# A change to a kernel

A Trainium2 kernel in raw Bass. Each change is traced through the code before it is run; then its result is given, and at the end why.

## The inputs

The reference program's inputs, by name, type and shape:

~~~text
L0_attn_video: float32 [8, 512, 128]
L0_attn_Wq: float32 [128, 128]
L0_attn_bq: float32 [128]
L0_attn_Wk: float32 [128, 128]
L0_attn_bk: float32 [128]
L0_attn_Wv: float32 [128, 128]
L0_attn_bv: float32 [128]
L0_attn_Wo: float32 [128, 128]
L0_attn_bo: float32 [128]
L0_attn_proj: float32 [32, 8]
L0_attn_W1: float32 [512, 128]
L0_attn_b1: float32 [512]
L0_attn_W2: float32 [128, 512]
L0_attn_b2: float32 [128]
L0_attn_g2: float32 [128]
L0_attn_be2: float32 [128]
L0_attn_g3: float32 [128]
L0_attn_be3: float32 [128]
L0_ffn_gate_W: float32 [8, 128]
L0_ffn_gate_b: float32 [8]
L0_ffn_wi_W: float32 [512, 128]
L0_ffn_wi_b: float32 [512]
L0_ffn_wo_W: float32 [128, 512]
L0_ffn_wo_b: float32 [128]
L0_ffn_lora_A: float32 [8, 4, 128]
L0_ffn_lora_B: float32 [8, 512, 4]
L0_c: float32 [8, 128]
L0_wmod: float32 [128, 768]
L1_attn_wq: float32 [128, 1024]
L1_attn_wk: float32 [128, 1024]
L1_attn_wv: float32 [128, 1024]
L1_attn_wo: float32 [1024, 128]
L1_attn_W1: float32 [16, 64, 64]
L1_attn_b1: float32 [16, 1, 64]
L1_attn_theta: float32 [16, 64, 1]
L1_attn_theta_bias: float32 [16, 1, 1]
L1_attn_alpha: float32 [64]
L1_attn_gamma: float32 [16, 1, 64]
L1_attn_beta: float32 [16, 1, 64]
L1_ffn_W_r: float32 [128, 128]
L1_ffn_W_k: float32 [128, 128]
L1_ffn_W_v: float32 [128, 128]
L1_ffn_mu_r: float32 [128]
L1_ffn_mu_k: float32 [128]
L1_c: float32 [8, 128]
L1_wmod: float32 [128, 768]
~~~

## The kernel

This version passes the check below. Parts that the changes do not touch are left out, as marked.

~~~python
from contextlib import ExitStack
import numpy as np
import concourse.bass as bass
from concourse import mybir
F32 = mybir.dt.float32
BF16 = mybir.dt.bfloat16
ALU = mybir.AluOpType
ACT = mybir.ActivationFunctionType
AX = mybir.AxisListType.X
B, N, D = 8, 512, 128
PAIRS = B // 2
T = N // 128
H0, DH, M = 16, 8, 32
FEAT = H0 * M
G = FEAT // 128
FF = 512
NF = FF // 128
E, R = 8, 4
GA = E + 2 * E * R
H, HD, K = 16, 64, 64
NJ = N // K
HW = H * HD
HP = H // 2
HH = H // 2
HALF = HH * HD
C = HD + 1
EPS_K, LN_EPS, TTT_EPS = 1e-4, 1e-5, 1e-6
NORM = DH ** -0.25
ROOT_HD = 8.0
def views(spec):
    where, at = {}, 0
    for name, width in spec:
        where[name] = (at, width)
        at += width
    return where, at
PACKS = {
# ... lines 37 to 41 left out
    "attn2": [("ctx_mask", 128), ("wo0", D), ("w1", FF), ("w2", NF * D)],
    "expert": [("gate_a", GA), ("wi", FF), ("wof", NF * D), ("lora_b", FF // 2), ("first", E)],
    "ttt": [("wk1", HW), ("wq1", HW), ("w_r", D), ("w_kf", D), ("w_vf", D)],
    "rows": [("bv", D), ("bo", D), ("b2", D), ("g3", D), ("be3", D), ("wo_b", D), ("gate_b", E), ("theta_bias", H)],
    "gam_bet_rows": [("gamma", HW), ("beta", HW)],
}
def shape_constants():
    head_of_dim = np.arange(D) // DH
    head_of_feat = np.arange(FEAT) // M
    same = (head_of_dim[:, None] == head_of_feat[None, :]).astype(np.float32)
    return {
        "ident": np.eye(128, dtype=np.float32),
        "proj_mask": same * np.float32(NORM),
        "ctx_mask": (np.arange(128)[:, None] % M // DH == np.arange(128)[None, :] // M).astype(np.float32),
        "half_square": (head_of_dim[:, None] == np.arange(H0)[None, :]).astype(np.float32) * np.float32(0.5 * NORM * NORM),
        "first": np.tile(np.arange(E, 0, -1, dtype=np.float32)[None, :], (128, 1)),
        "token_rate": np.tile(1.0 / np.arange(1, K + 1, dtype=np.float32), 2)[:, None].astype(np.float32),
    }
# ... lines 60 to 62 left out
SLOTS = 2 * NJ
ORDERS = {
# ... lines 65 to 78 left out
            "qaewvodfqfewdefwmmfoommmmmmppp"),
    "DVE": ("111110001001001100111010110010001111000011011000r0011azbca0z0bca1ez1yazbecy0bc0a1zee1yay0bcz1bcaze11yebaycz111bc00aze1"
            "bce000ayz10bcy1az0bec0yazembcyamz000b0caezye1101ba1cyezbceay0001yzebc011ymey11mmr10m01amzbac0z0bca1ez1bcaezy1bcyaemz0a"
            "1ye0zbcy10bcae11zybc111eaz1bc00ayz1beca1z000ybec0yaez0bce0yazymmbmcaz000e0bc0ayez1100b1ycea1zbcya1mze0ybc0mey11ey111r0"
            "mm01azambc0z0mbcea1z1bcayez0bc0yaez1ea1yzbcy1b0em11aczbcayez111b1c00aezy1bce0001yaz0byca0zbec0ayezmmybcmaze000byc0ae11"
            "z01bcya1mze1bcyaez000b11cyme0eyy11rmmazbcazmbcamzebaczyebcayzebmyaczeybcazebcayzebcayzemmbcayzebcayzebcayzebcayzebcayz"
            "emmbcayzebcyeayzbceymeymmmmmmm"),
    "POOL": ("zzzyyzzyyzzyyzzoyzyozyoozyzyzyzyozoyyyoozzzyzyzyyzzyozozyzyyzoyzozyyzyzyzyyyoooozzzyzyzyyzzyzozyoyzyzoyzoyzyzyzyzyooyy"
             "ozozzzyyzyzyzyzoyzyzooyzzyyzoyzyzoyyzyyooo"),
}
BANKS = ("0123456710234567314607321456073562071435620714356207143562071435620714356270143562701435674567456745747546754565746546"
         "4576454756547654765476546755645745465465657657467567547547547564765674564756476547547645754764567546745764576547654765"
         "4767546674567545674657465476476475675475746756745674567465746746754764756476464765476756475675745674564756756745674567"
         "4574546747647564745765464567465465465465476476457465746574675474756457654754765765765765457654654654764756746546746574"
         "6574654654675467476546764576457645745657457547546746746747654767564576576746574656754754756475647567475647547656476574"
         "6746746576457645745674564574765746574657457654675674657657456745674576475467546574657654574675746564574674676547654657"
         "6547654765476457576546754567547546475765456547564757467546547645674765746547645764576457464574574645674567647564745745"
         "67547546576576454654564756456456745")
PER_TOKEN = {"v": SLOTS, "z": SLOTS, "w": SLOTS, "y": SLOTS, "0": N_STEPS, "1": N_STEPS, "r": 1, "p": 1, "s": 2, "k": SLOTS, "l": SLOTS, "a": SLOTS, "b": SLOTS, "c": SLOTS, "d": SLOTS,
             "q": SLOTS, "e": SLOTS, "f": SLOTS, "o": NJ, "m": 2 * N_MIX}
WARM = {
    "hT1_0": 4, "kb0_0": 4, "den0_0": 4, "f100_0": 4, "h2T1_0": 8, "umT1_0": 8, "f210_0": 4, "f200_0": 4, "h3T0_0": 2, "kT_17": 4, "kT_33": 4, "o6_3": 8, "zq_63": 4, "r_6": 4, "h4_7": 16, "key_7": 8,
}
def turns(engine):
    taken = dict.fromkeys(PER_TOKEN, 0)
    for what in ORDERS[engine]:
        pair, step = divmod(taken[what], PER_TOKEN[what])
        taken[what] += 1
        yield what, pair, step
    assert all(n in (0, PAIRS * PER_TOKEN[what]) for what, n in taken.items()), taken
PER_BATCH = [f"ln{n}_{what}" for n in range(1, 6) for what in ("var", "std", "hat")]
PER_BATCH += ["k_max_ready", "k_stab_ready", "k_shifted", "k_exp", "q_exp", "x_layer0"]
PER_PAIR = [
    "x_moved", "dve_step", "rate_sig", "w_started",
    "w_ready", "z_squared", "z_var", "z_std", "scale_ready", "g_hat", "grad_base", "grad_ready", "k_scaled", "dw_done",
    "zq_squared", "zq_inv", "zq_ready", "att_step", "zq_var", "zq_std", "ln6_var", "ln6_std", "ln6_hat", "mix_ready", "key_ready", "x_ttt", "x_final",
]
def build(nc, a, out):
    with ExitStack() as ctx:
        def sb(name, shape, dtype=F32):
            return ctx.enter_context(nc.sbuf_tensor(name, shape, dtype))
        def new_sem(name):
            return ctx.enter_context(nc.semaphore(name))
        ps = ctx.enter_context(nc.psum_tensor("ps", [128, 8, 512], F32))
        bank = [ps[:, i, :] for i in range(8)]
        tile = {n: sb(f"pack_{n}", [128, views(PACKS[n])[1]]) for n in ("cols", "attn", "attn2", "expert", "ttt", "rows")}
        def part(pack, name):
            at, width = views(PACKS[pack])[0][name]
            return tile[pack][:, at:at + width]
        cT = tile["cols"][:, 0:2 * B].rearrange("p (l b) -> p l b", l=2)
        b_q0, b_k0, g2, be2, mu_r, mu_k, alpha, token_rate, b_1, b_i, betaT, gammaT = (
            part("cols", n) for n in ("bq", "bk", "g2", "be2", "mu_r", "mu_k", "alpha", "token_rate", "b1", "bi", "beta", "gamma"))
        ident, w_q0, w_k0, w_v0, half_square, proj_bd = (part("attn", n) for n in ("ident", "wq", "wk", "wv", "half_square", "proj"))
        w_o0, w_1 = (part("attn2", n) for n in ("wo0", "w1"))
        ctx_mask = part("attn2", "ctx_mask")
        w_2 = part("attn2", "w2").rearrange("p (f d) -> p f d", f=NF)
        w_ga, w_i, lora_b, first = (part("expert", n) for n in ("gate_a", "wi", "lora_b", "first"))
        w_of = part("expert", "wof").rearrange("p (f d) -> p f d", f=NF)
        w_k1, w_q1, w_r, w_kf, w_vf = (part("ttt", n) for n in ("wk1", "wq1", "w_r", "w_kf", "w_vf"))
# ... lines 138 to 152 left out
        g_ab0 = sb("g_ab0", [128, 2, 2, D])
        g_att, g_mix = sb("g_att", [128, 2, D]), sb("g_mix", [128, D])
        gg3 = sb("gg3", [128, 2, 2, D])
        x = sb("x", [128, 2, T, D])
        L = []
# ... lines 158 to 174 left out
        xc_pair = sb("xc", [128, 2, NJ, D])
# ... lines 176 to 195 left out
        stats6, mv6 = sb("stats6", [128, 4, 6]), sb("mv6", [128, 4, 2])
        std6, inv6 = sb("std6", [128, 4]), sb("inv6", [128, 4])
        hat6, h4, diff = sb("hat6", [128, 4, D]), sb("h4", [128, 4, 2, K]), sb("diff", [128, 4, 2, K])
        mix_r, mix_k = sb("mix_r", [128, 512]), sb("mix_k", [128, 512])
        h4_last = sb("h4_last", [128, 2])
        h4_flat, diff_flat = (t[:, :, :, :].rearrange("p j b t -> p (j b t)") for t in (h4, diff))
        kact = hat6[:, :, :].rearrange("p j d -> p (j d)")
        r_sb = h4_flat
# ... lines 204 to 221 left out
        S = {n: new_sem(n) for n in names}
        x_loaded = [new_sem(f"x_loaded_{u}") for u in range(2)]
        out_stored = new_sem("out_stored")
# ... lines 225 to 237 left out
        def loaded(eng, name):
            eng.wait_ge(loaded_sem[name], 16 * len(loads[name]))
        LEVELS = HD.bit_length() - 1
        N_LAYER0_SET = 4
        N_POOL_SET = N_LAYER0_SET + 4 * 4 + 4 + 1 + 1 + 2 * (4 + 1 + 4) + 1 + 4 + LEVELS + LEVELS + 1 + 4 + 4 + 8
        x_dram = a["x"].rearrange("b t p d -> b p t d")
        out_dram = out.rearrange("b (j t) d -> b t j d", t=K)
        fills = {}
        block = ctx.enter_context(nc.Block())
        def chunk(p, j):
            return h3_pair[:, p % 2, j, :, :].rearrange("p b t -> p (b t)")
        def slot_of(p, s):
            return (p, s, s // 2, s % 2, SLOTS * p + s, slice(HH * (s % 2), HH * (s % 2 + 1)), slice(HALF * (s % 2), HALF * (s % 2 + 1)))
        @block.tensor
        def _(pe):
# ... lines 253 to 255 left out
            def begin(name):
                b = int(BANKS[ring[0]])
                ring[0] += 1
                if count[b]:
                    pe.wait_ge(S[f"drained_{b}"], count[b])
                count[b] += 1
                for _ in range(WARM.get(name, 0)):
                    mm(bank[b], ident_bf[:, :], ident_bf[:, :].unsqueeze(1).broadcast_to([128, 4, 128]), start=True, stop=True)
                fills[name] = (b, count[b])
                return b
            def end(ins, b):
                ins.then_inc(S[f"filled_{b}"], 1)
            def ready(name):
                b, n = fills[name]
                pe.wait_ge(S[f"drained_{b}"], n)
            loaded(pe, "mod")
            pe.wait_ge(dve_set, 1)
            for n in range(12):
                last = mm(bank[7][:, n * B:(n + 1) * B], s_wmod[:, n * D:(n + 1) * D], s_sig[:, n // 6, :], start=True, stop=True)
            last.then_inc(pe_set, 1)
            loaded(pe, "attn")
            pe.wait_ge(pool_set, N_LAYER0_SET)
            def transposed_hat(name, p, u, sem):
                b = begin(f"{name}{u}_{p}")
                for t in range(T):
                    pe.wait_ge(S[f"{sem}_{u}"], T * p + t + 1)
                    last = nc.tensor.transpose(bank[b][:, t * 128:(t + 1) * 128], L[u]["hat"][:, t, :], ident[:, :])
                end(last, b)
            def layer0(p, step, u):
# ... lines 285 to 301 left out
                elif step in (Q_SHIFT, K_MAX):
                    name, src = ("xq", "qT") if step == Q_SHIFT else ("xk", "kT")
                    if p == 0:
                        pe.wait_ge(dve_set, 3)
                    ready(f"{src}{u}_{p}")
                    if step == Q_SHIFT:
# ... lines 308 to 320 left out
                elif step == STABLE:
                    b = begin(f"kmT{u}_{p}")
                    pe.wait_ge(S[f"k_max_ready_{u}"], p + 1)
                    end(nc.tensor.transpose(bank[b][0:H0, 0:128], l["kmx"][:, :], ident[:, :]), b)
                elif step == Q_FEATURES:
                    pe.wait_ge(S[f"q_exp_{u}"], T * (p + 1))
                    for g in range(G):
                        b = begin(f"fq{u}{g}_{p}")
# ... lines 329 to 336 left out
                elif step == K_SHIFT:
                    b = begin(f"kb{u}_{p}")
                    pe.wait_ge(S[f"k_stab_ready_{u}"], p + 1)
                    mm(bank[b][:, 0:T * H0], ones[0:H0, :], l["sd"][:, :].unsqueeze(1).broadcast_to([H0, T, H0]), start=True, stop=False)
                    for t in range(T):
                        last = mm(bank[b][:, t * H0:(t + 1) * H0], l["k2"][:, t * 128:(t + 1) * 128], half_square[:, :], start=False, stop=(t == T - 1))
                    end(last, b)
                elif step == CONTEXT:
                    loaded(pe, "attn2")
                    pe.wait_ge(S[f"k_exp_{u}"], T * (p + 1))
                    ready(f"v{u}_{p}")
                    b = begin(f"ctx{u}_{p}")
# ... lines 349 to 437 left out
            def turned(name, src, wait):
                b = begin(name)
                wait()
                for g in range(4):
                    last = nc.tensor.transpose(bank[b][:, g * 128:(g + 1) * 128], src[:, g * 128:(g + 1) * 128], ident[:, :])
                end(last, b)
            def predict(b, src, f):
                for h in range(HH * f, HH * (f + 1)):
                    for c in range(2):
                        last = mm(bank[b][64 * c:64 * c + 64, (h % HH) * HD:(h % HH + 1) * HD],
                                  src[:, h, 64 * c:64 * c + 64], w_sb[:, f, c, h % HH, :], start=True, stop=True)
                end(last, b)
            def gate_row(b, p, k, n):
                for c in range(2):
                    last = mm(bank[b][64 * c:64 * c + 64, 0:D], mod_all[:, k, 2 * p + c:2 * p + c + 1].broadcast_to([128, 64]), ident,
                              start=True, stop=True)
                end(last, b)
            def start_state(f):
                for n in (2 * f, 2 * f + 1):
                    if count[n]:
                        pe.wait_ge(S[f"drained_{n}"], count[n])
                    last = mm(bank[n][0:C, :], ident[0:C, 0:C], w_first[:, f, :, :].rearrange("c h d -> c (h d)"),
                              start=True, stop=True, skip_group_check=True)
                last.then_inc(S["w_started"], 1)
            def start(p):
                for u in range(2):
                    ready(f"h3T{u}_{p}")
                b = begin(f"rate_{p}")
                for j in range(NJ):
                    last = mm(bank[b][:, j * H:(j + 1) * H], chunk(p, j), w_theta[:, :], start=True, stop=True)
                end(last, b)
                gate_row(begin(f"g_att_{p}"), p, 8, 0)
            def composed():
                loaded(pe, "compose")
                b = begin("compose")
                for g in range(HP):
                    mm(bank[b][:, 0:D], s_wqT[:, g, :], s_wo[:, g, :], start=(g == 0), stop=(g == HP - 1))
                for g in range(HP):
                    last = mm(bank[b][:, D:2 * D], betaT[:, g:g + 1].broadcast_to([128, 128]), s_wo[:, g, :], start=(g == 0), stop=(g == HP - 1))
                end(last, b)
            def slot(what, p, s):
# ... lines 479 to 487 left out
                elif what == "a":
                    b = begin(f"z_{g}")
                    pe.wait_ge(S["w_ready"], (SLOTS + 2) * p + s + 1)
                    ready(f"kT_{g}")
                    predict(b, kT1, f)
# ... lines 493 to 496 left out
                elif what == "d":
                    pe.wait_ge(S["k_scaled"], g + 1)
                    pe.wait_ge(S["grad_ready"], g + 1)
                    for h in range(HH):
                        for c in range(2):
# ... lines 502 to 509 left out
                elif what == "e":
                    b = begin(f"zq_{g}")
                    pe.wait_ge(S["w_ready"], (SLOTS + 2) * p + s + 3)
                    ready(f"qT_{g}")
                    predict(b, qT1, f)
                elif what == "f":
                    turned(f"zT_{g}", zq_hat[:, cols], lambda: pe.wait_ge(S["zq_ready"], g + 1))
            def attended(p, j):
                b = begin(f"o{j}_{p}")
                if p == 0 and j == 0:
                    ready("compose")
                for f in range(2):
                    ready(f"zT_{SLOTS * p + 2 * j + f}")
                mm(bank[b][:, 0:D], chunk(p, j), w_qo[:, :], start=True, stop=False)
                for g in range(HP):
                    last = mm(bank[b][:, 0:D], zT[:, g, :], g_wo[:, g, :], start=False, stop=(g == HP - 1))
                end(last, b)
            def mixing(p, step):
                half, step = divmod(step, N_MIX)
                n = 2 * p + half
                if step == MIX_STATS and half == 0:
                    gate_row(begin(f"g_mix_{p}"), p, 11, 0)
                elif step == MIX_NORM:
                    b = begin(f"h4_{n}")
                    pe.wait_ge(S["ln6_hat"], n + 1)
                    for t in range(4):
                        last = nc.tensor.transpose(bank[b][:, t * 128:(t + 1) * 128], hat6[:, t, :], ident[:, :])
                    end(last, b)
                elif step == MIX_IN:
                    pe.wait_ge(S["mix_ready"], 2 * n + 2)
                    b = begin(f"key_{n}")
                    end(mm(bank[b], w_kf[:, :], mix_k[:, :], start=True, stop=True), b)
                    b = begin(f"r_{n}")
                    for t in range(4):
                        last = mm(bank[b][:, t * D:(t + 1) * D], mix_r[:, t * 128:(t + 1) * 128], w_r[:, :], start=True, stop=True)
                    end(last, b)
                elif step == MIX_OUT:
                    b = begin(f"val_{n}")
                    pe.wait_ge(S["key_ready"], n + 1)
                    for t in range(4):
                        last = mm(bank[b][:, t * D:(t + 1) * D], kact[:, t * 128:(t + 1) * 128], w_vf[:, :], start=True, stop=True)
                    end(last, b)
            layer1_set = False
            for what, p, step in turns("PE"):
                if what in "01":
                    layer0(p, step, int(what))
                    continue
                if not layer1_set:
                    loaded(pe, "ttt")
                    pe.wait_ge(pool_set, N_POOL_SET)
                    layer1_set = True
                if what == "r":
                    start(p)
                elif what == "p":
                    if p == 0:
                        composed()
                elif what == "s":
                    if p == 0:
                        start_state(step)
                elif what == "o":
                    attended(p, step)
                elif what == "m":
                    mixing(p, step)
                else:
                    slot(what, p, step)
        def filled(eng, name):
            b, n = fills[name]
            eng.wait_ge(S[f"filled_{b}"], n)
            return bank[b]
        def drained(name):
            return S[f"drained_{fills[name][0]}"]
        def ready(eng, name):
            b, n = fills[name]
            eng.wait_ge(S[f"drained_{b}"], n)
        @block.scalar
        def _(act):
            loaded(act, "mod")
            nc.scalar.activation(s_sig[:, :, :], cT, ACT.Sigmoid).then_inc(act_set, 1)
            def root(name, src, dst, u=None, scale=1.0, eps=LN_EPS):
                key = name if u is None else f"{name}_{u}"
                nc.scalar.activation(dst, src, ACT.Sqrt, bias=eps, scale=scale).then_inc(S[key], 1)
            for u in range(2):
# ... lines 592 to 596 left out
            def modulated(name, dst, shift, scl_):
                src = filled(act, name)
                nc.scalar.activation(dst, src, ACT.Identity, bias=shift, scale=scl_)\
                   .then_inc(drained(name), 1)
            def layer0(p, step, u):
# ... lines 602 to 636 left out
                elif step == ATTEND:
                    src = filled(act, f"den{u}_{p}")
                    nc.scalar.copy(l["y"][:, :, :].rearrange("p t d -> p (t d)"), src).then_inc(drained(f"den{u}_{p}"), 1)
                    filled(act, f"num{u}_{p}")
                    nc.scalar.copy(l["numT"], bank[fills[f"num{u}_{p}"][0]]).then_inc(drained(f"num{u}_{p}"), 1)
                elif step == LN2:
                    modulated(f"x1T{u}_{p}", l["kT"][:, :], be2[:, :], g2[:, :])
# ... lines 644 to 665 left out
            def state0(f):
                first = w_first[:, f, :, :].rearrange("p h d -> p (h d)").unsqueeze(1).broadcast_to([C, 2, HALF])
                nc.scalar.copy(ps[0:C, 2 * f:2 * f + 2, :], first)
                nc.scalar.copy(w_sb[:, f, :, :, :].rearrange("p b h d -> p b (h d)"), first).then_inc(S["w_ready"], 1)
            def state(f):
                nc.scalar.copy(w_sb[:, f, :, :, :].rearrange("p b h d -> p (b h d)"),
                               ps[0:C, 2 * f:2 * f + 2, :].rearrange("p a c -> p (a c)")).then_inc(S["w_ready"], 1)
            def split_heads(key, dst, f):
                src = filled(act, key).rearrange("p (g t) -> p g t", g=4)
                d = dst[0:HD, HH * f:HH * (f + 1), :].rearrange("p (g e) t -> p g e t", e=2)
                nc.scalar.copy(d[:, :, 0, :], src[0:HD])
                nc.scalar.copy(d[:, :, 1, :], src[HD:128]).then_inc(drained(key), 1)
            def start(p):
                ready(act, f"rate_{p}")
                nc.scalar.activation(eta[:, :, :], eta[:, :, :], ACT.Sigmoid).then_inc(S["rate_sig"], 1)
                src = filled(act, f"g_att_{p}")
                if p >= 2:
                    act.wait_ge(S["x_ttt"], NJ * (p - 1))
                nc.scalar.copy(g_att[:, p % 2, :], src[:, 0:D]).then_inc(drained(f"g_att_{p}"), 1)
            def composed():
                src = filled(act, "compose")
                nc.scalar.copy(w_qo[:, :], src[:, 0:D])
                nc.scalar.copy(bc_out1[:, :], src[:, D:2 * D]).then_inc(drained("compose"), 1)
            def slot(what, p, s):
# ... lines 690 to 710 left out
                elif what == "e":
                    src = filled(act, f"zq_{g}")
                    if g:
                        act.wait_ge(S["zq_var"], g)
                    nc.scalar.activation(sqq, src, ACT.Square).then_inc(S["zq_squared"], 1)
                    nc.scalar.copy(zq_hat[:, cols], src).then_inc(drained(f"zq_{g}"), 1)
                elif what == "w":
                    act.wait_ge(S["zq_var"], g + 1)
                    nc.scalar.activation(qstd[:, hs], qsum[:, hs], ACT.Sqrt, bias=TTT_EPS, scale=1.0 / HD).then_inc(S["zq_std"], 1)
                elif what == "f":
                    src = filled(act, f"zT_{g}")
                    nc.scalar.copy(zT[:, 4 * f:4 * f + 4, :].rearrange("p g t -> p (g t)"), src).then_inc(drained(f"zT_{g}"), 1)
            def attended(p, j):
                src = filled(act, f"o{j}_{p}")
                if NJ * p + j >= 2:
                    act.wait_ge(S["x_ttt"], NJ * p + j - 1)
                nc.scalar.copy(att1[:, j % 2, :], src[:, 0:D]).then_inc(drained(f"o{j}_{p}"), 1)
            def mixing(p, step):
                half, step = divmod(step, N_MIX)
                n = 2 * p + half
                if step == MIX_STATS:
                    act.wait_ge(S["ln6_var"], n + 1)
                    nc.scalar.activation(std6[:, :], mv6[:, :, 1], ACT.Sqrt, bias=LN_EPS).then_inc(S["ln6_std"], 1)
                    if half == 0:
                        src = filled(act, f"g_mix_{p}")
                        nc.scalar.copy(g_mix[:, :], src[:, 0:D]).then_inc(drained(f"g_mix_{p}"), 1)
                elif step == MIX_NORM:
                    src = filled(act, f"h4_{n}").rearrange("p (j b t) -> p j b t", j=4, b=2)
                    nc.scalar.activation(h4[:, :, 0, :], src[:, :, 0, :], ACT.Identity,
                                         bias=mod_all[:, 9, 2 * p:2 * p + 1], scale=mod_all[:, 10, 2 * p:2 * p + 1])
                    nc.scalar.activation(h4[:, :, 1, :], src[:, :, 1, :], ACT.Identity,
                                         bias=mod_all[:, 9, 2 * p + 1:2 * p + 2], scale=mod_all[:, 10, 2 * p + 1:2 * p + 2]).then_inc(drained(f"h4_{n}"), 1)
                elif step == MIX_IN:
                    src = filled(act, f"key_{n}")
                    nc.scalar.activation(kact, src, ACT.Relu).then_inc(drained(f"key_{n}"), 1)
                    ready(act, f"key_{n}")
                    nc.scalar.activation(kact, kact, ACT.Square).then_inc(S["key_ready"], 1)
                    src = filled(act, f"r_{n}")
                    nc.scalar.activation(r_sb, src, ACT.Sigmoid).then_inc(drained(f"r_{n}"), 1)
            for what, p, step in turns("ACT"):
                if what in "01":
                    layer0(p, step, int(what))
                elif what == "r":
                    start(p)
                elif what == "p":
                    if p == 0:
                        composed()
                elif what == "s":
                    if p == 0:
                        act.wait_ge(S["w_started"], step + 1)
                        state(step)
                    else:
                        act.wait_ge(S["dw_done"], SLOTS * p - 1 + step)
                        filled(act, f"zq_{SLOTS * p - 2 + step}")
                        state0(step)
                elif what == "o":
                    attended(p, step)
                elif what == "m":
                    mixing(p, step)
                else:
                    slot(what, p, step)
        @block.vector
        def _(dve):
            V = nc.vector
            steps = [0]
            def counted(ins, sem):
                steps[0] += 1
                ins.then_inc(sem, 1)
                return steps[0]
            set_steps = [0]
            def link0(ins):
                set_steps[0] += 1
                ins.then_inc(set_step, 1)
                dve.wait_ge(set_step, set_steps[0])
            def go_on(ins):
                return counted(ins, S["dve_step"])
            def settled(n):
                dve.wait_ge(S["dve_step"], n)
            def link(ins):
                settled(go_on(ins))
            def over(ap, n):
                return ap.unsqueeze(1).broadcast_to([128, n, D])
            def norm_stats(name, u, src):
                l = L[u]
                for t in range(T):
                    n = go_on(V.bn_stats(l["stats"][:, t, :], src[:, t, :]))
                settled(n)
                for t in range(T):
                    last = V.bn_aggr(l["mv"][:, t, :], l["stats"][:, t, :])
                last.then_inc(S[f"{name}_var_{u}"], 1)
            def norm_apply(name, p, u, src):
                l = L[u]
                dve.wait_ge(S[f"{name}_std_{u}"], p + 1)
                link(V.reciprocal(l["inv"][:, :], l["std"][:, :]))
                for t in range(T):
                    V.tensor_scalar(l["hat"][:, t, :], src[:, t, :], l["mv"][:, t, 0:1], l["inv"][:, t:t + 1],
                                    ALU.subtract, ALU.mult).then_inc(S[f"{name}_hat_{u}"], 1)
            def add_row(name, p, u, row):
                src = filled(dve, f"{name}{u}_{p}").rearrange("p (t d) -> p t d", t=T)
                V.tensor_tensor(L[u]["y"][:, :, :], src, over(row[:, :], T), ALU.add).then_inc(drained(f"{name}{u}_{p}"), 1)
                ready(dve, f"{name}{u}_{p}")
            loaded(dve, "mod")
# ... lines 813 to 840 left out
            def layer0(p, step, u):
# ... lines 842 to 850 left out
                elif step == QKV:
                    src = filled(dve, f"v{u}_{p}").rearrange("p (t d) -> p t d", t=T)
                    V.tensor_tensor(l["v"][:, :, :], src, over(bc_v0[:, :], T), ALU.add).then_inc(drained(f"v{u}_{p}"), 1)
                    ready(dve, f"gates{u}_{p}")
                    V.tensor_tensor(gg3[:, u, 0, :], g_ab0[:, u, 0, :], bc_g3[:, :], ALU.mult)
# ... lines 856 to 883 left out
                elif step == K_SHIFT:
                    shift = filled(dve, f"kb{u}_{p}")[:, 0:T * H0].rearrange("p (t g h) -> p t g h", t=T, g=G)
                    for t in range(T):
                        e = l["ek"][:, t, :, 0:128].rearrange("p g (h m) -> p g h m", m=M)
                        off = shift[:, t].unsqueeze(3).broadcast_to([128, G, H0 // G, M])
                        if t < T - 1:
                            V.tensor_tensor(e, e, off, ALU.subtract).then_inc(S[f"k_shifted_{u}"], 1)
                        else:
                            V.tensor_tensor(e, e, off, ALU.subtract).then_inc(drained(f"kb{u}_{p}"), 1)
                elif step == CONTEXT:
                    loaded(dve, "attn2")
# ... lines 895 to 947 left out
                elif step == EXPERT2:
                    src = filled(dve, f"y3{u}_{p}").rearrange("p (t d) -> p t d", t=T)
                    V.tensor_tensor(l["y"][:, :, :], src, over(g_ab0[:, u, 1, :], T), ALU.mult).then_inc(drained(f"y3{u}_{p}"), 1)
                    ready(dve, f"y3{u}_{p}")
                    settled(biased[u])
                    V.tensor_tensor(x[:, u, :, :], x[:, u, :, :], l["y"][:, :, :], ALU.add).then_inc(S[f"x_layer0_{u}"], 1)
                    dve.wait_ge(S[f"x_layer0_{u}"], p + 1)
# ... lines 955 to 957 left out
            def heads(ap):
                return ap.rearrange("p (h d) -> p h d", h=HH)
            def per_head(ap):
                return ap.unsqueeze(2).broadcast_to([ap.shape[0], HH, HD])
            half_way = [0, 0]
            def slot(what, p, s):
# ... lines 964 to 967 left out
                elif what == "z":
                    dve.wait_ge(S["z_std"], g + 1)
                    link(V.reciprocal(zinv[:, hs], zstd[:, hs]))
                    V.tensor_tensor(heads(zhat[:, cols]), heads(filled(dve, f"z_{g}")), per_head(zinv[:, hs]), ALU.mult).then_inc(drained(f"z_{g}"), 1)
                    V.tensor_tensor(scl[:, hs], zinv[:, hs], eta[:, j, hs], ALU.mult).then_inc(S["scale_ready"], 1)
                elif what == "b":
# ... lines 974 to 976 left out
                    ready(dve, f"z_{g}")
                    half_way[0] = go_on(V.tensor_tensor(tmp[:, :], gbase[:, cols], zhat[:, cols], ALU.mult))
                    half_way[1] = go_on(V.tensor_reduce(c12[:, f, 0, :], heads(gbase[:, cols]), AX, ALU.add))
                elif what == "c":
                    settled(half_way[0])
                    summed = go_on(V.tensor_reduce(c12[:, f, 1, :], heads(tmp[:, :]), AX, ALU.add))
                    settled(half_way[1])
                    V.scalar_tensor_tensor(heads(gbase[:, cols]), per_head(c12[:, f, 0, :]), -1.0 / HD, heads(gbase[:, cols]), ALU.mult, ALU.add).then_inc(S["grad_base"], 1)
                    settled(summed)
                    link(V.tensor_tensor(heads(tmp[:, :]), heads(zhat[:, cols]), per_head(c12[:, f, 1, :]), ALU.mult))
                    dve.wait_ge(S["grad_base"], g + 1)
                    if g:
                        dve.wait_ge(S["dw_done"], g)
                    V.tensor_tensor(grad[:, :, :], heads(gbase[:, cols]), heads(tmp[:, :]), ALU.subtract).then_inc(S["grad_ready"], 1)
                elif what == "e":
                    dve.wait_ge(S["zq_squared"], g + 1)
                    V.tensor_reduce(qsum[:, hs], heads(sqq), AX, ALU.add).then_inc(S["zq_var"], 1)
                elif what == "y":
                    dve.wait_ge(S["zq_std"], g + 1)
                    V.reciprocal(qinv[:, hs], qstd[:, hs]).then_inc(S["zq_inv"], 1)
            def start(p):
                if p == 0:
                    dve.wait_ge(pool_set, N_POOL_SET)
                src = filled(dve, f"rate_{p}")[:, 0:NJ * H].rearrange("p (j h) -> p j h", j=NJ)
                V.tensor_tensor(eta[:, :, :], src, bc_tb[:, :].unsqueeze(1).broadcast_to([128, NJ, H]), ALU.add).then_inc(drained(f"rate_{p}"), 1)
                dve.wait_ge(S["rate_sig"], p + 1)
                link(V.tensor_scalar(eta[:, :, :], eta[:, :, :], rate[:, :], None, ALU.mult))
            def mixing(p, step):
                half, step = divmod(step, N_MIX)
                n = 2 * p + half
                xh = xc_pair[:, p % 2, 4 * half:4 * half + 4, :]
                if step == MIX_STATS:
                    dve.wait_ge(S["x_ttt"], NJ * p + 4 * half + 4)
                    for j in range(4):
                        k = go_on(V.bn_stats(stats6[:, j, :], xh[:, j, :]))
                    settled(k)
                    for j in range(4):
                        last = V.bn_aggr(mv6[:, j, :], stats6[:, j, :])
                    last.then_inc(S["ln6_var"], 1)
                elif step == MIX_NORM:
                    dve.wait_ge(S["ln6_std"], n + 1)
                    link(V.reciprocal(inv6[:, :], std6[:, :]))
                    for j in range(4):
                        last = V.tensor_scalar(hat6[:, j, :], xh[:, j, :], mv6[:, j, 0:1], inv6[:, j:j + 1], ALU.subtract, ALU.mult)
                    last.then_inc(S["ln6_hat"], 1)
                elif step == MIX_SHIFT:
                    ready(dve, f"h4_{n}")
                    V.tensor_tensor(diff[:, :, :, 1:K], h4[:, :, :, 1:K], h4[:, :, :, 0:K - 1], ALU.subtract)
                    V.tensor_tensor(diff[:, 1:4, :, 0], h4[:, 1:4, :, 0], h4[:, 0:3, :, K - 1], ALU.subtract)
                    if half == 0:
                        V.tensor_copy(diff[:, 0, :, 0], h4[:, 0, :, 0])
                        link(V.tensor_copy(h4_last[:, :], h4[:, 3, :, K - 1]))
                    else:
                        link(V.tensor_tensor(diff[:, 0, :, 0], h4[:, 0, :, 0], h4_last[:, :], ALU.subtract))
                    V.scalar_tensor_tensor(mix_k[:, :], diff_flat, mu_k[:, :], h4_flat, ALU.mult, ALU.add).then_inc(S["mix_ready"], 1)
                    V.scalar_tensor_tensor(mix_r[:, :], diff_flat, mu_r[:, :], h4_flat, ALU.mult, ALU.add).then_inc(S["mix_ready"], 1)
                elif step == MIX_OUT:
                    dve.wait_ge(S["mix_ready"], 2 * n + 2)
                    ready(dve, f"r_{n}")
                    V.tensor_tensor(diff_flat, filled(dve, f"val_{n}"), r_sb, ALU.mult).then_inc(drained(f"val_{n}"), 1)
                    ready(dve, f"val_{n}")
                    ready(dve, f"g_mix_{p}")
                    o3 = diff_flat.rearrange("p (j d) -> p j d", j=4)
                    link(V.tensor_tensor(o3, o3, over(g_mix[:, :], 4), ALU.mult))
                    V.tensor_tensor(xh, xh, o3, ALU.add).then_inc(S["x_final"], 1)
            for what, p, step in turns("DVE"):
                if what in "01":
                    layer0(p, step, int(what))
                elif what == "r":
                    start(p)
                elif what == "m":
                    mixing(p, step)
                elif what in "azbcey":
                    slot(what, p, step)
        @block.sync
        def _(sp):
            def load(name):
                for dst, src in loads[name]:
                    sp.dma_start(dst, src).then_inc(loaded_sem[name], 16)
            def load_x(p):
                for u in range(2):
                    if p:
                        sp.wait_ge(S[f"ln5_hat_{u}"], T * p)
                    sp.dma_start(x[:, u, :, :], x_dram[2 * p + u, :, :, :]).then_inc(x_loaded[u], 16)
            def move_x(p):
                if p >= 2:
                    sp.wait_ge(out_stored, 64 * (p - 1))
                for b in range(2):
                    sp.wait_ge(S[f"x_layer0_{b}"], p + 1)
                    for odd in range(2):
                        sp.dma_start(xc_pair[64 * b:64 * b + 64, p % 2, :, :].rearrange("p (t o) d -> p t o d", o=2)[:, :, odd, :],
                                     x[64 * odd:64 * odd + 64, b, :, :]).then_inc(S["x_moved"], 16)
                sp.wait_ge(S["x_moved"], 64 * (p + 1))
            def store(p, half):
                sp.wait_ge(S["x_final"], 2 * p + half + 1)
                for b in range(2):
                    sp.dma_start(out_dram[2 * p + b, :, 4 * half:4 * half + 4, :],
                                 xc_pair[64 * b:64 * b + 64, p % 2, 4 * half:4 * half + 4, :]).then_inc(out_stored, 16)
            load("mod")
            load_x(0)
            for name in loads:
                if name != "mod":
                    load(name)
            for p in range(PAIRS):
                move_x(p)
                if p + 1 < PAIRS:
                    load_x(p + 1)
                for half in range(2):
                    if p:
                        store(p - 1, half)
            for half in range(2):
                store(PAIRS - 1, half)
            sp.wait_ge(out_stored, 64 * PAIRS)
        @block.gpsimd
        def _(pool):
            P = nc.gpsimd
            done = [0]
            def then(ins):
                done[0] += 1
                ins.then_inc(pool_set, 1)
                pool.wait_ge(pool_set, done[0])
            for t, value in ((ones[:, :], 1.0), (L[0]["ek"][:, :, :, 128:129], EPS_K), (L[1]["ek"][:, :, :, 128:129], EPS_K)):
                then(P.memset(t, value))
            loaded(pool, "attn")
            then(P.tensor_copy(ident_bf[:, :], ident))
            loaded(pool, "ttt")
            tt = P.tensor_tensor
            quarters = [slice(256 * n, 256 * (n + 1)) for n in range(4)]
            def then_all(instructions):
                for ins in instructions:
                    done[0] += 1
                    ins.then_inc(pool_set, 1)
                pool.wait_ge(pool_set, done[0])
            then_all(tt(w_t1[:, n], w_k1[:, n], s_wv[:, n], ALU.subtract) for n in quarters)
            then_all(tt(w_t1[:, n], w_t1[:, n], s_gam[:, n], ALU.mult) for n in quarters)
            then_all(tt(gamma2[:, n], s_gam[:, n], s_gam[:, n], ALU.mult) for n in quarters)
# ... lines 1113 to 1117 left out
            for n in range(3):
                row = slice(32 * n, 32 * n + 1)
                if n < 2:
                    then_all(P.tensor_copy(s_part[:, n4], gam_bet[:, n4]) for n4 in quarters)
                    then(P.tensor_copy(target_bias[row, :], s_part[row]))
                    then_all(tt(gam_bet[:, n4], gam_bet[:, n4], s_part[:, n4], ALU.subtract) for n4 in quarters)
                else:
                    then(P.tensor_copy(target_bias[row, :], gam_bet[row]))
            then_all(tt(s_the[:, n], s_the[:, n], w_k1[:, n], ALU.mult) for n in quarters)
# ... lines 1127 to 1138 left out
            then(P.tensor_scalar(s_mean[:, :], s_mean[:, :], 1.0 / HD, None, ALU.mult))
            heads4 = [slice(4 * n, 4 * n + 4) for n in range(4)]
            then_all(tt(w_first[:, n // 2, 4 * (n % 2):4 * (n % 2) + 4, :], s_w0[:, heads4[n], :],
                        s_mean[:, heads4[n]].unsqueeze(2).broadcast_to([C, 4, HD]), ALU.subtract) for n in range(4))
            loaded(pool, "compose")
            then_all(tt(g_wo[:, 2 * n:2 * n + 2, :], s_wo[:, 2 * n:2 * n + 2, :], gammaT[:, 2 * n:2 * n + 2].unsqueeze(2).broadcast_to([128, 2, D]), ALU.mult)
# ... lines 1145 to 1147 left out
            def heads(ap):
                return ap.rearrange("p (h d) -> p h d", h=HH)
            def per_head(ap):
                return ap.unsqueeze(2).broadcast_to([128, HH, HD])
            def slot(what, p, s):
# ... lines 1153 to 1162 left out
                elif what == "y":
                    ready(pool, f"zq_{g}")
                    pool.wait_ge(S["zq_inv"], g + 1)
                    P.tensor_tensor(heads(zq_hat[:, cols]), heads(zq_hat[:, cols]), per_head(qinv[:, hs]), ALU.mult).then_inc(S["zq_ready"], 1)
            def attended(p, j):
                ready(pool, f"o{j}_{p}")
                n, at = NJ * p + j, att1[:, j % 2, :]
                P.tensor_tensor(at, at, bc_out1[:, :], ALU.add).then_inc(S["att_step"], 1)
                pool.wait_ge(S["att_step"], 2 * n + 1)
                ready(pool, f"g_att_{p}")
                P.tensor_tensor(at, at, g_att[:, p % 2, :], ALU.mult).then_inc(S["att_step"], 1)
                pool.wait_ge(S["att_step"], 2 * n + 2)
                if j == 0:
                    pool.wait_ge(S["x_moved"], 64 * (p + 1))
                to = xc_pair[:, p % 2, j, :]
                P.tensor_tensor(to, to, at, ALU.add).then_inc(S["x_ttt"], 1)
            for what, p, step in turns("POOL"):
                if what in "zy":
# ... lines 1181 to 1183 left out
def laid_out(i):
# ... lines 1185 to 1192 left out
    parts = {
        "cols": dict(c0=v["L0_c"].T, c1=v["L1_c"].T, bq=col("L0_attn_bq"), bk=col("L0_attn_bk"), g2=col("L0_attn_g2"), be2=col("L0_attn_be2"),
                     mu_r=col("L1_ffn_mu_r"), mu_k=col("L1_ffn_mu_k"), alpha=np.tile(v["L1_attn_alpha"], 2)[:, None],
# ... lines 1196 to 1198 left out
        "attn": dict(ident=const["ident"], wq=v["L0_attn_Wq"].T, wk=v["L0_attn_Wk"].T, wv=v["L0_attn_Wv"].T, half_square=const["half_square"],
                     proj=np.tile(v["L0_attn_proj"].T, (H0, H0))),
# ... lines 1201 to 1212 left out
def kernel(**inputs):
    import concourse.bacc as bacc
    from concourse.bass_utils import run_bass_kernel_spmd
    arrays = laid_out(inputs)
    nc = bacc.Bacc("TRN2", target_bir_lowering=False, num_devices=1, dynamic_dma_scratch_size=1024)
    aps = {n: nc.dram_tensor(f"in_{n}", v.shape, mybir.dt.from_np(v.dtype), kind="ExternalInput").ap() for n, v in arrays.items()}
    out = nc.dram_tensor("out_x", (B, N, D), F32, kind="ExternalOutput").ap()
    build(nc, aps, out)
    r = run_bass_kernel_spmd(nc, [{f"in_{n}": v for n, v in arrays.items()}], core_ids=[0])
    return r.results[0]["out_x"]
~~~

## The check

Each version is built for the chip and then run in the instruction-level simulator with its race detector on. The run must end, and the outputs must be finite and agree with the reference within bounds. A version can fail by a data race, a semaphore race, a deadlock, NaN or inf, wrong values, a read of memory that it has not written, or a refusal by the build. The simulator fills memory that was never written with NaN and refuses most reads of bytes that still belong to an earlier tile.

## Change 1, to the kernel above

~~~diff
--- before.py
+++ after.py
@@ -97,7 +97,7 @@
 PER_TOKEN = {"v": SLOTS, "z": SLOTS, "w": SLOTS, "y": SLOTS, "0": N_STEPS, "1": N_STEPS, "r": 1, "p": 1, "s": 2, "k": SLOTS, "l": SLOTS, "a": SLOTS, "b": SLOTS, "c": SLOTS, "d": SLOTS,
              "q": SLOTS, "e": SLOTS, "f": SLOTS, "o": NJ, "m": 2 * N_MIX}
 WARM = {
-    "hT1_0": 4, "kb0_0": 4, "den0_0": 4, "f100_0": 4, "h2T1_0": 8, "umT1_0": 8, "f210_0": 4, "f200_0": 4, "h3T0_0": 2, "kT_17": 4, "kT_33": 4, "o6_3": 8, "zq_63": 4, "r_6": 4, "h4_7": 16, "key_7": 8,
+    "hT1_0": 4, "kb0_0": 4, "den0_0": 4, "f100_0": 4, "h2T1_0": 8, "umT1_0": 8, "f210_0": 4, "f200_0": 4, "h3T0_0": 2, "kT_17": 4, "kT_33": 4, "o6_3": 8, "zq_63": 4, "r_6": 4, "h4_7": 16, "key_7": 16,
 }
 def turns(engine):
     taken = dict.fromkeys(PER_TOKEN, 0)
@@ -111,7 +111,7 @@
 PER_PAIR = [
     "x_moved", "dve_step", "rate_sig", "w_started",
     "w_ready", "z_squared", "z_var", "z_std", "scale_ready", "g_hat", "grad_base", "grad_ready", "k_scaled", "dw_done",
-    "zq_squared", "zq_inv", "zq_ready", "att_step", "zq_var", "zq_std", "ln6_var", "ln6_std", "ln6_hat", "mix_ready", "key_ready", "x_ttt", "x_final",
+    "zq_squared", "zq_inv", "zq_ready", "att_step", "zq_var", "zq_std", "ln6_var", "ln6_std", "ln6_hat", "mix_ready", "key_ready", "x_ttt", "x_final", "val_half",
 ]
 def build(nc, a, out):
     with ExitStack() as ctx:
@@ -531,15 +531,16 @@
                     gate_row(begin(f"g_mix_{p}"), p, 11, 0)
                 elif step == MIX_NORM:
                     b = begin(f"h4_{n}")
-                    pe.wait_ge(S["ln6_hat"], n + 1)
                     for t in range(4):
+                        pe.wait_ge(S["ln6_hat"], 4 * n + t + 1)
                         last = nc.tensor.transpose(bank[b][:, t * 128:(t + 1) * 128], hat6[:, t, :], ident[:, :])
                     end(last, b)
                 elif step == MIX_IN:
-                    pe.wait_ge(S["mix_ready"], 2 * n + 2)
                     b = begin(f"key_{n}")
+                    pe.wait_ge(S["mix_ready"], 2 * n + 1)
                     end(mm(bank[b], w_kf[:, :], mix_k[:, :], start=True, stop=True), b)
                     b = begin(f"r_{n}")
+                    pe.wait_ge(S["mix_ready"], 2 * n + 2)
                     for t in range(4):
                         last = mm(bank[b][:, t * D:(t + 1) * D], mix_r[:, t * 128:(t + 1) * 128], w_r[:, :], start=True, stop=True)
                     end(last, b)
@@ -547,8 +548,14 @@
                     b = begin(f"val_{n}")
                     pe.wait_ge(S["key_ready"], n + 1)
                     for t in range(4):
+                        if n == 2 * PAIRS - 1 and t == 2:
+                            end(last, b)
+                            b = fills[f"key_{n}"][0]
                         last = mm(bank[b][:, t * D:(t + 1) * D], kact[:, t * 128:(t + 1) * 128], w_vf[:, :], start=True, stop=True)
-                    end(last, b)
+                    if n == 2 * PAIRS - 1:
+                        last.then_inc(S["val_half"], 1)
+                    else:
+                        end(last, b)
             layer1_set = False
             for what, p, step in turns("PE"):
                 if what in "01":
@@ -741,6 +748,8 @@
                     nc.scalar.activation(h4[:, :, 1, :], src[:, :, 1, :], ACT.Identity,
                                          bias=mod_all[:, 9, 2 * p + 1:2 * p + 2], scale=mod_all[:, 10, 2 * p + 1:2 * p + 2]).then_inc(drained(f"h4_{n}"), 1)
                 elif step == MIX_IN:
+                    if n == 2 * PAIRS - 1:
+                        nc.scalar.activation(std6[:, 0:1], std6[:, 0:1], ACT.Sigmoid)
                     src = filled(act, f"key_{n}")
                     nc.scalar.activation(kact, src, ACT.Relu).then_inc(drained(f"key_{n}"), 1)
                     ready(act, f"key_{n}")
@@ -1001,13 +1010,30 @@
                 V.tensor_tensor(eta[:, :, :], src, bc_tb[:, :].unsqueeze(1).broadcast_to([128, NJ, H]), ALU.add).then_inc(drained(f"rate_{p}"), 1)
                 dve.wait_ge(S["rate_sig"], p + 1)
                 link(V.tensor_scalar(eta[:, :, :], eta[:, :, :], rate[:, :], None, ALU.mult))
+            def last_half(p, n, xh):
+                first, second = (slice(256 * k, 256 * (k + 1)) for k in range(2))
+                o3 = diff_flat.rearrange("p (j d) -> p j d", j=4)
+                val = filled(dve, f"val_{n}")
+                ready(dve, f"r_{n}")
+                ready(dve, f"g_mix_{p}")
+                k = go_on(V.tensor_tensor(diff_flat[:, first], val[:, first], r_sb[:, first], ALU.mult))
+                settled(k)
+                k = go_on(V.tensor_tensor(o3[:, 0:2, :], o3[:, 0:2, :], over(g_mix[:, :], 2), ALU.mult))
+                dve.wait_ge(S["val_half"], 1)
+                val = bank[fills[f"key_{n}"][0]]
+                V.tensor_tensor(diff_flat[:, second], val[:, second], r_sb[:, second], ALU.mult).then_inc(drained(f"val_{n}"), 1)
+                settled(k)
+                V.tensor_tensor(xh[:, 0:2, :], xh[:, 0:2, :], o3[:, 0:2, :], ALU.add).then_inc(S["x_final"], 1)
+                ready(dve, f"val_{n}")
+                link(V.tensor_tensor(o3[:, 2:4, :], o3[:, 2:4, :], over(g_mix[:, :], 2), ALU.mult))
+                V.tensor_tensor(xh[:, 2:4, :], xh[:, 2:4, :], o3[:, 2:4, :], ALU.add).then_inc(S["x_final"], 1)
             def mixing(p, step):
                 half, step = divmod(step, N_MIX)
                 n = 2 * p + half
                 xh = xc_pair[:, p % 2, 4 * half:4 * half + 4, :]
                 if step == MIX_STATS:
-                    dve.wait_ge(S["x_ttt"], NJ * p + 4 * half + 4)
                     for j in range(4):
+                        dve.wait_ge(S["x_ttt"], NJ * p + 4 * half + j + 1)
                         k = go_on(V.bn_stats(stats6[:, j, :], xh[:, j, :]))
                     settled(k)
                     for j in range(4):
@@ -1017,8 +1043,7 @@
                     dve.wait_ge(S["ln6_std"], n + 1)
                     link(V.reciprocal(inv6[:, :], std6[:, :]))
                     for j in range(4):
-                        last = V.tensor_scalar(hat6[:, j, :], xh[:, j, :], mv6[:, j, 0:1], inv6[:, j:j + 1], ALU.subtract, ALU.mult)
-                    last.then_inc(S["ln6_hat"], 1)
+                        V.tensor_scalar(hat6[:, j, :], xh[:, j, :], mv6[:, j, 0:1], inv6[:, j:j + 1], ALU.subtract, ALU.mult).then_inc(S["ln6_hat"], 1)
                 elif step == MIX_SHIFT:
                     ready(dve, f"h4_{n}")
                     V.tensor_tensor(diff[:, :, :, 1:K], h4[:, :, :, 1:K], h4[:, :, :, 0:K - 1], ALU.subtract)
@@ -1033,6 +1058,9 @@
                 elif step == MIX_OUT:
                     dve.wait_ge(S["mix_ready"], 2 * n + 2)
                     ready(dve, f"r_{n}")
+                    if n == 2 * PAIRS - 1:
+                        last_half(p, n, xh)
+                        return
                     V.tensor_tensor(diff_flat, filled(dve, f"val_{n}"), r_sb, ALU.mult).then_inc(drained(f"val_{n}"), 1)
                     ready(dve, f"val_{n}")
                     ready(dve, f"g_mix_{p}")
@@ -1084,9 +1112,14 @@
                 for half in range(2):
                     if p:
                         store(p - 1, half)
-            for half in range(2):
-                store(PAIRS - 1, half)
-            sp.wait_ge(out_stored, 64 * PAIRS)
+            store(PAIRS - 1, 0)
+            for quarter in range(2):
+                sp.wait_ge(S["x_final"], 2 * PAIRS + quarter)
+                js = slice(4 + 2 * quarter, 6 + 2 * quarter)
+                for b in range(2):
+                    sp.dma_start(out_dram[2 * (PAIRS - 1) + b, :, js, :],
+                                 xc_pair[64 * b:64 * b + 64, (PAIRS - 1) % 2, js, :]).then_inc(out_stored, 16)
+            sp.wait_ge(out_stored, 64 * PAIRS + 32)
         @block.gpsimd
         def _(pool):
             P = nc.gpsimd
~~~

### Trace

1. The hunks, in order.
 - `WARM["key_7"]` goes from 8 to 16, so eight more warm matmuls go into key_7's bank.
 - `PER_PAIR` gains the semaphore `val_half`.
 - PE MIX_NORM: the `ln6_hat` wait becomes one per t, at 4n+t+1.
 - PE MIX_IN: `begin(key)` comes first, then a wait on `mix_ready` 2n+1; `r` waits for 2n+2.
 - PE MIX_OUT, n=7: t=0,1 go to val_7's bank and t=2,3 to key_7's bank, columns 256–511. The former ends with `filled`, the latter with `val_half`.
 - ACT MIX_IN, n=7: a Sigmoid in place on `std6[:, 0:1]`.
 - DVE: new `last_half`; MIX_STATS waits `x_ttt` per chunk; each of MIX_NORM's four `tensor_scalar` increments `ln6_hat`; MIX_OUT at n=7 calls `last_half`.
 - SP: the last half is stored in two quarters, and the final `out_stored` wait grows by 32.

2. The warm matmuls. `begin` first does `pe.wait_ge(S[f"drained_{b}"], count[b])`, then writes all 512 columns with start and stop set. The real key matmul, `bank[b]` with start=True, overwrites them. Sixteen instead of eight adds time only.

3. Who creates `val_half`? `S = {n: new_sem(n) for n in names}`; the lines forming `names` are left out, but every other `PER_PAIR` entry, such as `x_final`, is used as `S["x_final"]`. The named semaphores come to roughly a hundred (21 doubled per batch, 28, 16 for banks, some loads), against the 256 that the Trainium skill's page "Trainium Kernel Development and Optimization" gives.

4. `ln6_hat` counts. Before: one per n. Now DVE gives 1..4 for n=0, 13..16 for n=3, 29..32 for n=7. PE waits 4n+t+1, which is 1..4, 13..16 and 29..32. The printed waiters are PE's only. Each increment sits on the `tensor_scalar` that writes `hat6[:, t, :]`, so transpose t reads a finished slice while DVE writes other slices. The PE write bank was acquired by `begin`, and `filled` still follows the fourth transpose.

5. Is `hat6` rewritten at n while PE still reads `kact` (the same bytes) for n-1? DVE's MIX_OUT n-1 waits `filled(dve, f"val_{n}")` for that n-1, which comes on the last of four value matmuls, before MIX_NORM n. The split form exists only at n=7, which has no successor. No overlap.

6. `x_ttt` in MIX_STATS. Pool increments once per chunk, after writing `xc_pair[:, p % 2, j, :]`. DVE waits 8p+4half+j+1: for n=0 that is 1..4, for n=7 it is 29..32. Pool may be writing chunk j+1 while DVE reads chunk j, but the bytes differ. The last wait equals the former one, so MIX_NORM and MIX_OUT still follow all four.

7. `mix_ready`. DVE writes `mix_k` first (2n+1), then `mix_r` (2n+2), both increments on one engine whose queue is strict FIFO. PE's key matmul reads only `mix_k`; the r matmuls wait 2n+2 before reading `mix_r`.
 Could key finishing early let ACT overwrite something DVE still reads? ACT's Relu writes `kact`, which is `hat6`; DVE's remaining `mix_r` instruction reads `diff` and `h4`. `hat6`'s PE readers, the transposes, precede the key matmul on PE. ACT's Sigmoid into `r_sb`, which is `h4`, waits for `filled` of r_n, and hence for 2n+2.
 Moving `begin(key)` ahead of the wait asks for the same conditions on the same queue, and DVE's `mix_r` needs nothing from PE in between; no cycle appears.

8. The bank split at n=7. Which banks? h4_7 requires `ln6_hat` 29 and upward, thus `x_ttt` 32, thus o7_3 and everything before it; so the last four fills are h4_7, key_7, r_7, val_7. If `BANKS` is used to its end, its last digits "6745" give key 7, r 4, val 5. (The PE order string is left out, but dependencies fix this tail.) The banks are distinct.

9. May PE write bank 7 at t=2? ACT's Relu reads bank 7 and increments `drained` of key_7; ACT waits `ready(act, f"key_{n}")`, squares `kact`, then increments `key_ready`. PE waited `key_ready` ≥ 8 before t=0. So the read of bank 7 has ended, and no later `begin` takes it. Start=True clears bits of a bank whose earlier data is dead; t=2 and t=3 occupy disjoint columns and do not accumulate, so t=3's clearing does no harm.

10. `end(last, b)` at t==2 attaches to t=1's matmul, emitted just before, which had no increment. `filled` of val_7 thus means columns 0–255 of bank 5 are written. `val_half` is on t=3; PE matmuls complete in program order, so 1 covers t=2 and t=3. While DVE reads bank 5, PE writes bank 7, and ACT's read of bank 4 is a third bank: no bank collision.

11. `last_half` by hand. It waits `filled` val_7, `ready` r_7 (so `r_sb` is written) and `g_mix_3`. `mix_ready` ≥ 16 was waited before the call, so reads of `diff` are over.
 - The first product writes `diff_flat[:, 0:256]`; `settled(k)` holds the gate product, which reads it.
 - The gate product has shape [128, 2, 128] on `o3[:, 0:2]`, the same columns, with `over(g_mix, 2)` matching.
 - After `val_half`, the second product reads `bank[fills["key_7"][0]][:, 256:512]` and writes `diff_flat` 256–511. PSUM supplies only one input.
 - `settled(k)` waits for the gate product; the add updates `xh[:, 0:2]`, `x_final` 8.
 - `ready(dve, val_7)` waits for the second product; `link` settles its gate product; the last add gives `x_final` 9.
 Every read of a DVE result has its wait. The `drained` increment for bank 5 rides on a read of bank 7, yet its sole user is this wait.

12. Sigmoid on `std6`. Does DVE's `reciprocal(inv6, std6)` race it? The reciprocal is linked before the n=7 `tensor_scalar`s, which raise `ln6_hat`, which PE awaits before h4_7, whose `filled` ACT waited on in MIX_NORM, ahead of MIX_IN. The chain also covers ACT's own Sqrt through `ln6_std`. Column 0 was written for n=7, is finite, and is read by nobody afterwards.

13. SP. `store(3, 0)` waits 7, which n=6 supplies. The quarters wait 8 and 9. Slices 4:6 and 6:8 match `xh[:, 0:2]` and `xh[:, 2:4]`, since half=1 begins at chunk 4. Both sides are [64, 2, 128]. The first quarter's DMA reads chunks 4–5 while DVE writes 6–7. `out_stored`: three pairs give 192, then 2+4 DMAs give 96, total 288 = 64·4+32. The earlier waits `64 * (p - 1)` are untouched.

14. Weighing. No fault follows from the printed lines. The riskiest access is PE's write of the value product's second half into key_7's bank; `pe.wait_ge(S["key_ready"], n + 1)`, behind ACT's `ready(act, f"key_{n}")`, closes it, and `dve.wait_ge(S["val_half"], 1)` closes the read. The residue is the unseen construction of `names` and the PE order. The forecast is a pass.

Verdict before the run: it passes the check (chance of passing: 93 in 100).

### Result

The version passed the check.

## Why change 1 passed

A near version failed with a data race:

~~~text
PsumBankConflict: PSUM bank conflict (core 0): DVE READ(ps) and the earlier PE WRITE(ps) both use PSUM bank 5, partitions 0-31, and nothing orders them: the earlier instruction is PE instruction #6042 and engine DVE is only synchronized with PE instructions through #6040.
Prior Instruction I-7986 :  PE Matmult out=[dt.float32@ps_set+2944:[[4096, 128], [1, 128]]] in=[dt.float32@pack_ttt_set+2304:[[2432, 128], [1, 128]], dt.float32@hat6_set+384:[[512, 128], [1, 128]]] start_tensor_calc=True stop_tensor_calc=True tile_size=(128, 128) tile_position=(0, 0)  update:S[filled_5]++1
[cut]
~~~

From that version to this one:

~~~diff
--- before.py
+++ after.py
@@ -549,8 +549,12 @@
                     pe.wait_ge(S["key_ready"], n + 1)
                     for t in range(4):
+                        if n == 2 * PAIRS - 1 and t == 2:
+                            end(last, b)
+                            b = fills[f"key_{n}"][0]
                         last = mm(bank[b][:, t * D:(t + 1) * D], kact[:, t * 128:(t + 1) * 128], w_vf[:, :], start=True, stop=True)
-                        if n == 2 * PAIRS - 1 and t == 1:
-                            last.then_inc(S["val_half"], 1)
-                    end(last, b)
+                    if n == 2 * PAIRS - 1:
+                        last.then_inc(S["val_half"], 1)
+                    else:
+                        end(last, b)
             layer1_set = False
             for what, p, step in turns("PE"):
@@ -1010,11 +1014,12 @@
                 first, second = (slice(256 * k, 256 * (k + 1)) for k in range(2))
                 o3 = diff_flat.rearrange("p (j d) -> p j d", j=4)
-                val = bank[fills[f"val_{n}"][0]]
-                dve.wait_ge(S["val_half"], 1)
+                val = filled(dve, f"val_{n}")
+                ready(dve, f"r_{n}")
                 ready(dve, f"g_mix_{p}")
                 k = go_on(V.tensor_tensor(diff_flat[:, first], val[:, first], r_sb[:, first], ALU.mult))
                 settled(k)
                 k = go_on(V.tensor_tensor(o3[:, 0:2, :], o3[:, 0:2, :], over(g_mix[:, :], 2), ALU.mult))
-                filled(dve, f"val_{n}")
+                dve.wait_ge(S["val_half"], 1)
+                val = bank[fills[f"key_{n}"][0]]
                 V.tensor_tensor(diff_flat[:, second], val[:, second], r_sb[:, second], ALU.mult).then_inc(drained(f"val_{n}"), 1)
                 settled(k)
~~~

The riskiest place is the final value product, which DVE now starts to read while PE is still producing its second half. In this version the two halves lie in different banks. At `t == 2` PE runs `end(last, b)`, so `filled_5` rises on the second matmul, and then sets `b = fills[f"key_{n}"][0]`. DVE's first product, behind `filled(dve, f"val_{n}")`, reads bank 5 after PE's last write there. Its second product reads key_7's bank only after `dve.wait_ge(S["val_half"], 1)`, which now sits on the fourth matmul. That bank is free, since PE waited for `key_ready`, which ACT raises after `ready(act, f"key_{n}")`.

The near version kept all four matmuls in val_7's bank and raised `val_half` at `t == 1`. DVE then read columns 0–255 while the last two matmuls wrote columns 256–511 of the same bank. The message fits: the PE write at `ps_set+2944` is column 384 of bank 5, it carries `filled_5`, and DVE was synchronized only through #6040, two instructions before #6042.

The message judges by bank and partitions, and the rule is stated in the Trainium skill's page "PSUM — Partial Sum Buffer": two engines on one bank and quadrant collide even at disjoint columns.

On a chip. No chip run of this version is shown, and a pass in the simulator leaves that open.

The trace in hindsight. The forecast was right. Steps 9 and 10 decided it: the second half goes to a bank whose reader has finished, and `end(last, b)` at `t == 2` ends the writes to val_7's bank before DVE reads it. Bank 5 for val_7, taken in step 8 from the tail of `BANKS`, agrees with the message. Step 3 rested on the left-out lines that form `names`, and step 8 on the left-out PE order string; the pass settles that `val_half` exists.

To carry over. When a consumer on another engine starts on part of a matmul result early, check that the part still being written lies in a different PSUM bank (or quadrant), not merely in other columns, and that each half has its own completion wait.
